# A change to a kernel

A Trainium2 kernel in Tile. Each change is traced through the code before it is run; then its result is given, and at the end why.

## The inputs

The reference program's inputs, by name, type and shape:

~~~text
L0_attn_a_x: float32 [8, 256, 128]
L0_attn_a_Mq: float32 [128, 512]
L0_attn_a_Mk: float32 [128, 512]
L0_attn_a_Mv: float32 [128, 128]
L0_attn_b_wq: float32 [128, 128]
L0_attn_b_w_down: float32 [128, 64]
L0_attn_b_wk_up: float32 [64, 128]
L0_attn_b_wv_up: float32 [64, 128]
L0_attn_b_wo: float32 [128, 128]
L0_ffn_w_gate: float32 [128, 8]
L0_ffn_b_gate: float32 [8]
L0_ffn_W1: float32 [8, 128, 512]
L0_ffn_b1: float32 [8, 512]
L0_ffn_W2: float32 [8, 512, 128]
L0_ffn_b2: float32 [8, 128]
~~~

## The kernel

This version passes the check below. Parts that the changes do not touch are left out, as marked.

~~~python
from contextlib import ExitStack
import concourse.bass as bass
import concourse.tile as tile
from concourse import mybir
from concourse.bass import ts
from concourse.masks import make_identity
from concourse._compat import with_exitstack
F32 = mybir.dt.float32
I32 = mybir.dt.int32
BF16 = mybir.dt.bfloat16
AF = mybir.ActivationFunctionType
ALU = mybir.AluOpType
AX = mybir.AxisListType
P = 128
EPS = 1e-5
PAGE = 32
ROPE_THETA = 10000.0
@with_exitstack
def kernel_body(
    ctx: ExitStack,
    tc: tile.TileContext,
    x: bass.AP,
# ... lines 23 to 41 left out
):
    nc = tc.nc
    B, T, D = x.shape
    E, _, FF = W1.shape
    L = w_down.shape[1]
    KS = 64
    HA = Mq.shape[1] // KS
    NT = 4
    NG = B * T // (NT * P)
    NM = FF // P
    TH = B * T // 2
    NTH = TH // P
    CAP = 192
    NS = E * CAP // P
    const = ctx.enter_context(tc.tile_pool(name="const", bufs=1))
    xp = ctx.enter_context(tc.tile_pool(name="xp", bufs=7))
    ln = ctx.enter_context(tc.tile_pool(name="ln", bufs=2))
    big = ctx.enter_context(tc.tile_pool(name="big", bufs=2))
    mid = ctx.enter_context(tc.tile_pool(name="mid", bufs=2))
    sm = ctx.enter_context(tc.tile_pool(name="sm", bufs=4))
    PSUM = bass.MemoryType.PSUM
    pm = ctx.enter_context(tc.tile_pool(name="pm", bufs=3, space=PSUM))
    ps = ctx.enter_context(tc.tile_pool(name="ps", bufs=2, space=PSUM))
    po = ctx.enter_context(tc.tile_pool(name="po", bufs=1, space=PSUM))
    hbm = ctx.enter_context(tc.tile_pool(name="hbm", bufs=1, space=bass.MemoryType.DRAM))
    def misc(name):
        return pm.tile([P, 512], F32, tag="m", name=name)
    def accum(name):
        return po.tile([P, 512], F32, tag="o", name=name)
    def expert(name):
        return pm.tile([P, 512], F32, tag="m", name=name)
    def two_banks(name):
        return ps.tile([P, 2, 512], F32, tag="s", name=name)
    def new_x(name):
        return xp.tile([P, NT, D], F32, tag="x", name=name)
    x_rows = x.rearrange("b t d -> (b t) d")
    xs = [new_x(f"x_in{g}") for g in range(NG)]
    def load_x(g):
        nc.sync.dma_start(
            xs[g], x_rows[ts(g, NT * P), :].rearrange("(n p) d -> p n d", p=P)
        )
    def const_tile(shape, name, src, eng=None):
        t = const.tile(shape, F32, tag=name, name=name)
        (eng or nc.sync).dma_start(t, src)
        return t
# ... lines 87 to 92 left out
    wg_sb = const_tile([D, E], "wg_sb", w_gate)
    bg_sb = const_tile([P, E], "bg_sb", b_gate.partition_broadcast(P))
    b1_rows = const_tile([E * NM, P], "b1_rows", b1.rearrange("e (m p) -> (e m) p", p=P))
    b2_rows = const_tile([E, D], "b2_rows", b2)
    W1_sb = const.tile([D, E, FF], F32, tag="W1_sb", name="W1_sb")
    W2_sb = const.tile([P, E, NM, D], F32, tag="W2_sb", name="W2_sb")
# ... lines 99 to 110 left out
    b2x = const.tile([P, NS // 3, 3, D], F32, tag="b2x", name="b2x")
    b2_pairs = b2.rearrange("(p two) d -> two p d", two=2)
    nc.sync.dma_start(b2x[:, :, 0, :], b2_pairs[0].partition_broadcast(P))
    nc.sync.dma_start(b2x[0:64, :, 1, :], b2_pairs[0].partition_broadcast(64))
    nc.sync.dma_start(b2x[64:P, :, 1, :], b2_pairs[1].partition_broadcast(64))
    nc.sync.dma_start(b2x[:, :, 2, :], b2_pairs[1].partition_broadcast(P))
    ident = const.tile([P, P], F32, tag="ident", name="ident")
    make_identity(nc, ident)
    ones = const.tile([P, P], F32, tag="ones", name="ones")
    nc.gpsimd.memset(ones, 1.0)
    earlier = const.tile([P, P], F32, tag="earlier", name="earlier")
    nc.gpsimd.affine_select(
        earlier, ones, [[1, P]], ALU.is_gt, 0.0, base=0, channel_multiplier=-1
    )
    zeros = mid.tile([P, 4 * D], F32, tag="u3", name="zeros", bufs=1)
    nc.gpsimd.memset(zeros, 0.0)
    over = const.tile([P, 1], F32, tag="over", name="over")
    nc.gpsimd.memset(over, 0.0)
    neg_half = const.tile([P, NT], F32, tag="neg_half", name="neg_half")
    nc.gpsimd.memset(neg_half, -0.5)
    section = [col[:, r : r + 1] for r in range(4)]
    even_v, odd_v = col[:, 4:5], col[:, 5:6]
    first = col[:, 6:14]
    region = const.tile([P, E], F32, tag="region", name="region")
    nc.vector.tensor_scalar(region, first, -float(TH), float(TH * E), ALU.mult, ALU.add)
    base = const.tile([P, E], F32, tag="base", name="base")
    nc.vector.tensor_scalar(base, first, -float(CAP), float(CAP * E), ALU.mult, ALU.add)
    b1T = const.tile([P, E * NM], F32, tag="b1T", name="b1T")
    b2T = const.tile([P, E], F32, tag="b2T", name="b2T")
    pb = misc("pb")
    nc.tensor.transpose(pb[:, 0 : E * NM], b1_rows, ident[: E * NM, : E * NM])
    nc.tensor.transpose(pb[:, 64 : 64 + E], b2_rows, ident[:E, :E])
    nc.scalar.copy(b1T, pb[:, 0 : E * NM])
    nc.scalar.copy(b2T, pb[:, 64 : 64 + E])
    extra = const.tile([P, 2, 4, T], BF16, tag="extra", name="extra")
    eighth = page[:, 0, T - 1 : T]
    behind = [section[(r + 1) % 4] for r in range(4)]
    mask_q = mid.tile([P, T], F32, tag="u1", name="mask_q", bufs=1)
    mask_k = mid.tile([P, T], F32, tag="u2", name="mask_k", bufs=1)
    nc.vector.scalar_tensor_tensor(
        mask_q, page[:, 0, :], eighth, page[:, 0, :], ALU.mult, ALU.subtract
    )
    nc.vector.tensor_scalar(mask_q, mask_q, -1.0, None, ALU.mult)
# ... lines 154 to 157 left out
    sum_w = const.tile([P, 4, 32], F32, tag="sum_w", name="sum_w")
# ... lines 159 to 161 left out
    vz = [const.tile([P, NT, 4, D], F32, tag=f"vz{k}", name=f"vz{k}") for k in range(2)]
    for k in range(2):
        nc.gpsimd.memset(vz[k], 0.0)
    top = [const.tile([P, 2, P], F32, tag=f"top{b}", name=f"top{b}") for b in range(2)]
    for b in range(2):
        nc.gpsimd.memset(top[b], 0.0)
    def layernorm_T(xt, name, h=None):
        mv = sm.tile([P, NT, 2], F32, tag="mv", name=f"mv_{name}")
        for i in range(NT):
            st = sm.tile([P, 6], F32, tag="st", name=f"st_{name}_{i}")
            nc.vector.bn_stats(st, xt[:, i, :])
            nc.vector.bn_aggr(mv[:, i, :], st)
        rstd = sm.tile([P, NT], F32, tag="rstd", name=f"rstd_{name}")
        ve = sm.tile([P, NT], F32, tag="ve", name=f"ve_{name}")
        nc.vector.tensor_scalar(ve, mv[:, :, 1], EPS, None, ALU.add)
        nc.gpsimd.tensor_tensor(rstd, ve, neg_half, ALU.pow)
        if h is None:
            h = ln.tile([P, NT, D], F32, tag="h", name=f"h_{name}", bufs=1)
        pt = misc(f"pt_{name}")
        for i in range(NT):
            nc.vector.tensor_scalar(
                h[:, i, :], xt[:, i, :], mv[:, i, 0:1], rstd[:, i : i + 1],
                ALU.subtract, ALU.mult,
            )
            nc.tensor.transpose(pt[:, ts(i, P)], h[:, i, :], ident)
        hT = ln.tile([P, NT * P], F32, tag="hT", name=f"hT_{name}")
        nc.scalar.copy(hT, pt)
        return hT
    def add_transposed(xt, yT, name):
        pt = misc(f"pt_{name}")
        for i in range(NT):
            nc.tensor.transpose(pt[:, ts(i, P)], yT[:, ts(i, P)], ident)
        xn = new_x(f"x_{name}")
        nc.vector.tensor_add(
            xn.rearrange("p n d -> p (n d)"), xt.rearrange("p n d -> p (n d)"), pt
        )
        return xn
    def attn_a(g, xt):
        n = f"a{g}"
        hT = layernorm_T(xt, n)
        qT = big.tile([P, HA, HA, 32], F32, tag="q8", name=f"qT_{n}")
        kT = big.tile([P, HA, HA, 32], F32, tag="k8", name=f"kT_{n}")
        for j0 in range(0, HA, 2):
            for w_sb, dst in ((Mq_sb, qT), (Mk_sb, kT)):
# ... lines 206 to 217 left out
                if dst is qT:
                    nc.scalar.mul(dv, src, 1.0 / KS ** 0.5)
                else:
                    nc.vector.tensor_copy(dv, src)
        pv = misc(f"pv_{n}")
        for i in range(NT):
            nc.tensor.matmul(
                pv[:, ts(i, P)], lhsT=hT[:, ts(i, P)], rhs=Mv_sb, start=True, stop=True
            )
        v = mid.tile([P, NT, 2, 4, 16], F32, tag="u1", name=f"v_{n}", bufs=1)
        nc.scalar.copy(v.rearrange("p n c i d -> p (n c i d)"), pv)
        vs = mid.tile([P, 2, NT, 4, 16], F32, tag="u2", name=f"vs_{n}", bufs=1)
        for j in range(4):
            for i in range(4):
                nc.gpsimd.tensor_copy(
                    vs[ts(i, 32), :, :, j, :].rearrange("p c n d -> p n c d"),
                    v[ts(j, 32), :, :, i, :],
                )
        vs_b = vs.rearrange("p c (b n) j d -> p b c (n j d)", b=2)
        HH = HA // 2
        pav = [None]
        def scores(h):
            S = two_banks(f"S_{n}_{h}")
# ... lines 241 to 249 left out
            nmax = sm.tile([P, 2, 2], F32, tag="nmax", name=f"nmax_{n}_{h}")
# ... lines 251 to 253 left out
            ex = mid.tile([P, 2, 2, T], F32, tag="ex", name=f"ex_{n}_{h}", bufs=4)
            den = sm.tile([P, 2, 2], F32, tag="den", name=f"den_{n}_{h}")
# ... lines 256 to 261 left out
            rden = sm.tile([P, 2, 2], F32, tag="rden", name=f"rden_{n}_{h}")
            nc.vector.reciprocal(rden, den)
            vh = mid.tile([P, 2, 2, P], F32, tag="vh", name=f"vh_{n}_{h}")
            nc.gpsimd.tensor_tensor(
                vh, vs_b, rden.unsqueeze(3).to_broadcast([P, 2, 2, P]), ALU.mult
            )
            return ex, vh
        yT = mid.tile([P, 2, T], F32, tag="yT", name=f"yT_{n}", bufs=2)
        def values(h, ex, vh):
            if h % HH == 0:
                pav[0] = accum(f"pav_{n}_{h}").rearrange(
                    "p (b h j t) -> p b h j t", b=2, h=HH, j=2
                )
            for b in range(2):
                for c in range(2):
                    for q in range(4):
                        nc.tensor.matmul(
                            pav[0][ts(q, 32), b, h % HH, :, :],
                            lhsT=vh[:, b, c, ts(q, 32)],
                            rhs=ex[:, b, c, ts(q, 64)],
                            start=(c == 0),
                            stop=(c == 1),
                        )
            if h % HH == HH - 1:
                yv = yT[:, :, ts(h // HH, HH * 32)].rearrange("p b (h t) -> p b h t", t=32)
                tmp = mid.tile([P, 2, HH, 32], F32, tag="rden", name=f"ytmp_{n}_{h}", bufs=1)
                nc.vector.tensor_scalar(tmp, pav[0][:, :, :, 0, :], even_v, None, ALU.mult)
                nc.vector.scalar_tensor_tensor(
                    yv, pav[0][:, :, :, 1, :], odd_v, tmp, ALU.mult, ALU.add
                )
# ... lines 292 to 300 left out
    def ffn_dense(g, xt, n):
        n = f"{n}{g}"
        hT = layernorm_T(xt, n)
        pg = misc(f"pg_{n}")
# ... lines 305 to 308 left out
        def small(name):
            return sm.tile([P, NT, E], F32, tag=name, name=f"{name}_{n}", bufs=2)
        def row(name):
            return sm.tile([P, NT], F32, tag=name, name=f"{name}_{n}", bufs=2)
        def wide(t):
            return t.unsqueeze(2).to_broadcast([P, NT, E])
        def over_tiles(t):
            return t.unsqueeze(1).to_broadcast([P, NT, E])
        lg, d, eq, sc, ex, wt = (small(s) for s in ("lg", "d", "eq", "sc", "gex", "wt"))
        mx, m2, den, pr = (row(s) for s in ("mx", "m2", "gden", "pr"))
# ... lines 319 to 327 left out
        nc.vector.tensor_tensor(eq, sc, wide(m2), ALU.is_equal)
        nc.vector.tensor_reduce(den, ex, AX.X, ALU.add)
        nc.vector.reciprocal(pr, den)
        nc.vector.tensor_tensor(wt, eq, wide(pr), ALU.mult)
        pw = misc(f"pw_{n}")
        for i in range(NT):
            nc.tensor.transpose(pw[:E, ts(i, P)], wt[:, i, :], ident)
        wT = sm.tile([E, NT * P], F32, tag="wT", name=f"wT_{n}", bufs=1)
        nc.scalar.copy(wT, pw[:E, :])
        def hidden(e):
            h1 = big.tile([P, NM, NT * P], F32, tag="q8", name=f"h1_{n}_{e}")
            for m in range(NM):
                H = expert(f"H_{n}_{e}_{m}")
                bias = b1T[:, e * NM + m : e * NM + m + 1]
                nc.tensor.matmul(
                    H, lhsT=W1_sb[:, e, ts(m, P)], rhs=hT, start=True, stop=True
                )
                if m % 2 == 0:
                    nc.scalar.activation(h1[:, m, :], H, AF.Relu, bias=bias)
                else:
                    nc.vector.tensor_scalar(h1[:, m, :], H, bias, 0.0, ALU.add, ALU.max)
            return h1
        acc = mid.tile([P, NT * P], F32, tag="u1", name=f"acc_{n}", bufs=1)
        def project(e, h1):
            pw = misc(f"pwb_{n}_{e}")
            nc.tensor.matmul(pw, lhsT=sel[:, e, :], rhs=wT, start=True, stop=True)
            wb = mid.tile([P, NT * P], F32, tag="u2", name=f"wb_{n}_{e}", bufs=1)
            nc.scalar.copy(wb, pw)
            py = expert(f"py_{n}_{e}")
            for m in range(NM):
                nc.tensor.matmul(
                    py, lhsT=W2_sb[:, e, m, :], rhs=h1[:, m, :],
                    start=(m == 0), stop=(m == NM - 1),
                )
            dst = acc if e == 0 else mid.tile([P, NT * P], F32, tag="vh", name=f"part_{n}_{e}")
            nc.vector.scalar_tensor_tensor(dst, py, b2T[:, e : e + 1], wb, ALU.add, ALU.mult)
            if e:
                nc.gpsimd.tensor_add(acc, acc, dst)
        pending = None
        for e in range(E):
# ... lines 368 to 370 left out
            pending = now
            yield
        project(*pending)
        return add_transposed(xt, acc, n)
    to_expert = [hbm.tile([E, TH, D], F32, tag=f"tx{b}", name=f"tx{b}") for b in range(2)]
    of_expert = [hbm.tile([E * CAP, D], F32, tag=f"ox{b}", name=f"ox{b}") for b in range(2)]
    for b in range(2):
        for e in range(E):
            nc.gpsimd.dma_start(
                to_expert[b][e, 0:CAP, :].rearrange("(p n) d -> p (n d)", p=48),
                zeros[0:48, :],
            )
    def by_tile(buf):
        pairs = buf.rearrange("(p two) c d -> two p c d", two=2)
        def rows(two, lo, hi):
            return pairs[two, :, lo:hi, :].rearrange("p c d -> c p d")
        return (
            (rows(0, 0, P), slice(0, P), 0),
            (rows(0, P, CAP), slice(0, 64), 1),
            (rows(1, 0, 64), slice(64, P), 1),
            (rows(1, 64, CAP), slice(0, P), 2),
        )
    def ffn(half, xt, n):
        n = f"{n}{half}"
        hs = []
        pg = misc(f"pg_{n}")
        for k in range(2):
            h = ln.tile([P, NT, D], F32, tag="hf", name=f"hf_{n}_{k}", bufs=2)
            hT = layernorm_T(xt[k], f"{n}_{k}", h)
            hs.append(h)
            for i in range(NT):
                nc.tensor.matmul(
                    pg[:, ts(k * NT + i, E)], lhsT=hT[:, ts(i, P)], rhs=wg_sb,
                    start=True, stop=True,
                )
            yield
        def small(name):
            return sm.tile([P, NTH, E], F32, tag=f"r{name}", name=f"{name}_{n}", bufs=2)
        def row(name, dt=F32):
            return sm.tile([P, NTH], dt, tag=f"r{name}", name=f"{name}_{n}", bufs=2)
        def wide(t):
            return t.unsqueeze(2).to_broadcast([P, NTH, E])
        def over_tiles(t):
            return t.unsqueeze(1).to_broadcast([P, NTH, E])
        lg, d, eq, sc, ex, rk = (small(s) for s in ("lg", "d", "eq", "sc", "gex", "rk"))
        mx, m2, den, pr, ps_ = (row(s) for s in ("mx", "m2", "gden", "pr", "pos"))
        nc.vector.tensor_tensor(
            lg, pg[:, : NTH * E].rearrange("p (n e) -> p n e", e=E), over_tiles(bg_sb), ALU.add
        )
        nc.vector.tensor_reduce(mx, lg, AX.X, ALU.max)
        nc.vector.tensor_tensor(eq, lg, wide(mx), ALU.is_equal)
        nc.vector.tensor_tensor(sc, eq, over_tiles(first), ALU.mult)
        nc.vector.tensor_reduce(m2, sc, AX.X, ALU.max)
        nc.vector.tensor_tensor(eq, sc, wide(m2), ALU.is_equal)
        before = misc(f"before_{n}")
        nc.tensor.matmul(
            before[:, : NTH * E], lhsT=earlier, rhs=eq.rearrange("p n e -> p (n e)"),
            start=True, stop=False,
        )
        for i in range(NTH - 1):
            nc.tensor.matmul(
                before[:, (i + 1) * E : NTH * E],
                lhsT=ones,
                rhs=eq[:, i : i + 1, :].to_broadcast([P, NTH - 1 - i, E]),
                start=False,
                stop=(i == NTH - 2),
            )
        nc.vector.tensor_tensor(
            rk, before[:, : NTH * E].rearrange("p (n e) -> p n e", e=E), over_tiles(region),
            ALU.add,
        )
        nc.vector.tensor_tensor(rk, rk, eq, ALU.mult)
        nc.vector.tensor_reduce(ps_, rk, AX.X, ALU.add)
        pos = row("posi", I32)
        nc.vector.tensor_scalar(pos, ps_, float(E * TH - 1), None, ALU.min)
        puts = []
        for i in range(NTH):
            put = nc.gpsimd.indirect_dma_start(
                out=to_expert[half].rearrange("e c d -> (e c) d"),
                out_offset=bass.IndirectOffsetOnAxis(ap=pos[:, i : i + 1], axis=0),
                in_=hs[i // NT][:, i % NT, :],
                in_offset=None,
            )
            for other in puts:
                tc.declare_no_dep(put.ins, other.ins, reason="rows of their own")
            puts.append(put)
        yield
        nc.vector.tensor_tensor(d, lg, wide(mx), ALU.subtract)
        nc.scalar.activation(ex, d, AF.Exp)
        nc.vector.tensor_reduce(den, ex, AX.X, ALU.add)
        nc.vector.reciprocal(pr, den)
        before3 = before[:, : NTH * E].rearrange("p (n e) -> p n e", e=E)
        nc.vector.tensor_tensor(rk, before3, eq, ALU.mult)
        nc.vector.tensor_reduce(mx, rk, AX.X, ALU.max)
        nc.vector.tensor_tensor(rk, before3, over_tiles(base), ALU.add)
        nc.vector.tensor_tensor(rk, rk, eq, ALU.mult)
        nc.vector.tensor_reduce(ps_, rk, AX.X, ALU.add)
        pos2 = row("posi2", I32)
        nc.vector.tensor_scalar(pos2, ps_, float(E * CAP - 1), None, ALU.min)
        most = sm.tile([P, 1], F32, tag="most", name=f"most_{n}")
        nc.vector.tensor_reduce(most, mx, AX.X, ALU.max)
        nc.vector.tensor_tensor(over, over, most, ALU.max)
        rows = ln.tile([P, NS // 3, 3, D], F32, tag="rows", name=f"rows_{n}", bufs=2)
        for src, parts, place in by_tile(to_expert[half]):
            nc.sync.dma_start(rows[parts, :, place, :], src)
        yield
        rT = ln.tile([P, NS * P], F32, tag="rT", name=f"rT_{n}", bufs=1)
        flat = rows.rearrange("p a b d -> p (a b) d")
        for q in range(NS // 4):
            pt = misc(f"prt_{n}_{q}")
            for i in range(4):
                nc.tensor.transpose(pt[:, ts(i, P)], flat[:, 4 * q + i, :], ident)
            nc.any.tensor_copy(rT[:, ts(q, 512)], pt)
            yield
        def hidden(e):
            h1 = big.tile([P, NM, CAP], F32, tag="h1r", name=f"h1_{n}_{e}", bufs=3)
            for m2_ in range(NM // 2):
                H = expert(f"H_{n}_{e}_{m2_}")
                for j in range(2):
                    m = 2 * m2_ + j
                    nc.tensor.matmul(
                        H[:, ts(j, CAP)], lhsT=W1_sb[:, e, ts(m, P)],
                        rhs=rT[:, ts(e, CAP)], start=True, stop=True,
                    )
                for j in range(2):
                    m = 2 * m2_ + j
                    bias = b1T[:, e * NM + m : e * NM + m + 1]
                    if m2_ == 0:
                        nc.scalar.activation(h1[:, m, :], H[:, ts(j, CAP)], AF.Relu, bias=bias)
                    else:
                        nc.vector.tensor_scalar(
                            h1[:, m, :], H[:, ts(j, CAP)], bias, 0.0, ALU.add, ALU.max
                        )
            return h1
        ys = ln.tile([P, NS // 3, 3, D], F32, tag="rows", name=f"ys_{n}", bufs=2)
        def project(p, h1s):
            py = expert(f"py_{n}_{p}")
            for two, cols, place in ((0, slice(0, P), 0), (1, slice(64, CAP), 2)):
                for m in range(NM):
                    nc.tensor.matmul(
                        py[:, ts(place, D)], lhsT=h1s[two][:, m, cols],
                        rhs=W2_sb[:, 2 * p + two, m, :],
                        start=(m == 0), stop=(m == NM - 1),
                    )
            for m in range(NM):
                for two, cols in ((0, slice(P, CAP)), (1, slice(0, 64))):
                    nc.tensor.matmul(
                        py[ts(two, 64), ts(1, D)], lhsT=h1s[two][:, m, cols],
                        rhs=W2_sb[:, 2 * p + two, m, :],
                        start=(m == 0), stop=(m == NM - 1),
                    )
            nc.vector.tensor_tensor(
                ys[:, p, :, :], py[:, : 3 * D].rearrange("p (b d) -> p b d", b=3),
                b2x[:, p, :, :], ALU.add,
            )
        pending = None
        for p in range(E // 2):
            h1s = []
            for two in range(2):
                h1s.append(hidden(2 * p + two))
                if pending and two == 0:
                    project(*pending)
                yield
            pending = (p, h1s)
        project(*pending)
        nc.sync.dma_start(
            of_expert[half].rearrange("(t p) d -> p t d", p=P), ys.rearrange("p a b d -> p (a b) d")
        )
        yield
        yg = ln.tile([P, NTH, D], F32, tag="yg", name=f"yg_{n}", bufs=1)
        out_x = [new_x(f"x_{n}_{k}") for k in range(2)]
        for i in range(NTH):
            nc.gpsimd.indirect_dma_start(
                out=yg[:, i, :],
                out_offset=None,
                in_=of_expert[half],
                in_offset=bass.IndirectOffsetOnAxis(ap=pos2[:, i : i + 1], axis=0),
            )
            nc.vector.scalar_tensor_tensor(
                out_x[i // NT][:, i % NT, :], yg[:, i, :], pr[:, i : i + 1],
                xt[i // NT][:, i % NT, :], ALU.mult, ALU.add,
            )
        return out_x
    DH = 8
    def project_b(g, xt):
        n = f"b{g}"
        hT = layernorm_T(xt, n)
        def projected(name, lhs, rhs):
            p = misc(f"p{name}_{n}")
            for i in range(NT):
                nc.tensor.matmul(
                    p[:, ts(i, P)], lhsT=lhs[:, ts(i, P)], rhs=rhs, start=True, stop=True
                )
            return p
        def rotated(p, w, name):
            t1 = mid.tile([P, 2, 2 * D], F32, tag="u1", name=f"rt1_{name}_{n}", bufs=1)
            t2 = mid.tile([P, 2, D, 2], F32, tag="u2", name=f"rt2_{name}_{n}", bufs=1)
            nc.vector.tensor_tensor(
                t1, p.rearrange("p (b c) -> p b c", b=2),
                rope[:, 2 * w : 2 * w + 1, :].to_broadcast([P, 2, 2 * D]), ALU.mult,
            )
            p2 = p.rearrange("p (b c y) -> p b c y", b=2, y=2)
            s2 = rope[:, 2 * w + 1, :].rearrange("p (c y) -> p c y", y=2)
            for y in range(2):
                nc.vector.tensor_tensor(
                    t2[:, :, :, y], p2[:, :, :, 1 - y],
                    s2[:, :, y].unsqueeze(1).to_broadcast([P, 2, D]), ALU.mult,
                )
            rt = mid.tile([P, NT, D], F32, tag="u3", name=f"rt_{name}_{n}", bufs=1)
            nc.gpsimd.tensor_add(
                rt.rearrange("p n d -> p (n d)"),
                t1.rearrange("p b c -> p (b c)"),
                t2.rearrange("p b c y -> p (b c y)"),
            )
            pt = misc(f"prt_{name}_{n}")
            for i in range(NT):
                nc.tensor.transpose(pt[:, ts(i, P)], rt[:, i, :], ident)
            xT = big.tile([P, 4, 2, T], F32, tag=("q8", "k8")[w], name=f"{name}T_{n}")
            for r in range(4):
                nc.vector.scalar_tensor_tensor(
                    xT[:, r, :, :], pt.rearrange("p (b t) -> p b t", b=2), section[r],
                    extra[:, w, r : r + 1, :].to_broadcast([P, 2, T]), ALU.mult, ALU.add,
                )
            return xT
        qT = rotated(projected("q", hT, wq_sb), 0, "q")
        pl = misc(f"pl_{n}")
        nc.tensor.matmul(pl[:L, :], lhsT=wd_sb, rhs=hT, start=True, stop=True)
        latT = mid.tile([L, NT * P], F32, tag="vh", name=f"latT_{n}")
        nc.scalar.copy(latT, pl[:L, :])
        kT = rotated(projected("k", latT, wk_sb), 1, "k")
        pv = projected("v", latT, wv_sb).rearrange(
            "p (n g r d) -> p n g r d", n=NT, r=4, d=DH
        )
        for r in range(4):
            nc.scalar.copy(
                vz[g % 2][:, :, r, :].rearrange("p n (g r d) -> p n g r d", r=4, d=DH)[
                    :, :, :, r, :
                ],
                pv[:, :, :, r, :],
            )
        yT = mid.tile([P, 2, T], F32, tag="yT", name=f"yT_{n}", bufs=2)
        return qT, kT, vz[g % 2], yT
    def attn_b(groups, xts):
        n = f"b{groups[0]}"
        parts = [None] * len(groups)
        entries = [(k, b) for k in range(len(groups)) for b in range(2)]
        def largest(at, r, gp):
            (k, b), S = entries[at], two_banks(f"S_{n}_{at}_{r}_{gp}")
            qT, kT = parts[k][:2]
# ... lines 620 to 639 left out
        def exps(at, q2, r, gp, got):
# ... lines 641 to 654 left out
            def after():
                ex = mid.tile(
                    [P, 2, 3 * P], F32, tag="ex", name=f"bex_{n}_{at}_{r}_{gp}", bufs=4
                )
                nc.scalar.activation(ex, S[:, :, 0 : 3 * P], AF.Exp)
                got[gp] = ex
            return product, after
        def side_by_side(*pairs):
            for wide in (True, False):
                for gg in range(2):
                    for product, _ in pairs:
                        product(gg, wide)
            for _, after in pairs:
                after()
        def lowered(at):
# ... lines 670 to 674 left out
            q2 = big.tile([P, 4, T], F32, tag="q2", name=f"q2_{n}_{at}", bufs=1)
# ... lines 676 to 679 left out
            return q2
        def values(at, acc, r, exs):
            k, b = entries[at]
            vk = parts[k][2]
            for to0 in (0, T):
                for c, to, of in ((0, slice(to0, to0 + T), slice(0, T)),
                                  (1, slice(to0 + P, to0 + T), slice(T, 3 * P))):
                    for gg in range(4):
                        lhsT = sum_w[:, r, :] if to0 else vk[:, 2 * b + c, r, ts(gg, 32)]
                        nc.tensor.matmul(
                            acc[ts(gg, 32), to], lhsT=lhsT, rhs=exs[gg // 2][:, gg % 2, of],
                            start=(r == 0 and to0 == 0 and c == 0),
                            stop=(r == 3 and to0 == T and c == 1),
                            skip_group_check=True,
                        )
        def finish(at, acc):
            k, b = entries[at]
            rden = mid.tile([P, T], F32, tag="rden", name=f"rden_{n}_{at}", bufs=1)
            nc.vector.reciprocal(rden, acc[:, T : 2 * T])
            nc.vector.tensor_tensor(parts[k][3][:, b, :], acc[:, 0:T], rden, ALU.mult)
# ... lines 700 to 711 left out
        parts[0] = project_b(groups[0], xts[0])
        yield
        for r in range(4):
            side_by_side(*(largest(0, r, gp) for gp in range(2)))
            yield
        out_x = []
        for at, (k, b) in enumerate(entries):
            q2 = lowered(at)
            if b == 0 and k + 1 < len(groups):
                parts[k + 1] = project_b(groups[k + 1], xts[k + 1])
                yield
            acc = accum(f"acc_{n}_{at}")
            pending = None
            for r in range(4):
                got = [None, None]
                if at + 1 < len(entries):
                    for gp in range(2):
                        side_by_side(
# ... lines 730 to 743 left out
    out_rows = out.rearrange("b t d -> (b t) d")
    def store(g):
        nc.sync.dma_start(
            out_rows[ts(g, NT * P), :].rearrange("(n p) d -> p n d", p=P), xs[g]
        )
    def together(*stages):
        running = [[0.0, 1.0 / n, gs, gen] for gs, n, gen in stages]
        while running:
            stage = min(running, key=lambda r: r[0])
            stage[0] += stage[1]
            try:
                next(stage[3])
            except StopIteration as done:
                got = done.value if isinstance(done.value, list) else [done.value]
                for g, t in zip(stage[2], got):
                    xs[g] = t
                running.remove(stage)
    def chain(*gens):
        got = []
        for gen in gens:
            got.append((yield from gen))
        return got
    def halves(k):
        return [2 * k, 2 * k + 1]
    def a_of(k):
        return (halves(k), 18, chain(*(attn_a(g, xs[g]) for g in halves(k))))
    def b_of(k):
        return (halves(k), 44, attn_b(halves(k), [xs[g] for g in halves(k)]))
    def f_of(k, n):
        return (halves(k), 17, ffn(k, [xs[g] for g in halves(k)], n))
    together(a_of(0))
    together(a_of(1), f_of(0, "f"))
    together(b_of(0), f_of(1, "f"))
    together(b_of(1), f_of(0, "e"))
    for g in halves(0):
        store(g)
    together(f_of(1, "e"))
    for g in halves(1):
        store(g)
    pov = misc("pov")
    nc.tensor.transpose(pov[0:1, 0:P], over, ident)
    most = sm.tile([1, 1], F32, tag="most1", name="most1")
    nc.vector.tensor_reduce(most, pov[0:1, 0:P], AX.X, ALU.max)
    flag = sm.tile([1, 1], I32, tag="flag", name="flag")
    nc.vector.tensor_scalar(flag, most, CAP - 0.5, None, ALU.is_gt)
    many = nc.values_load(flag[0:1, 0:1], min_val=0, max_val=1)
    with tc.If(many != 0):
        xs[:] = [new_x(f"x_again{g}") for g in range(NG)]
        sel = ln.tile([E, E, P], F32, tag="yg", name="sel", bufs=1)
        nc.sync.dma_start(sel, c_sel)
        for g in range(NG):
            load_x(g)
        for g in range(NG):
            together(([g], 1, attn_a(g, xs[g])))
            together(([g], 1, ffn_dense(g, xs[g], "F")))
            together(([g], 1, attn_b([g], [xs[g]])))
            together(([g], 1, ffn_dense(g, xs[g], "E")))
            store(g)
_INS = [
# ... lines 803 to 806 left out
_OUTS = [((8, 256, 128), "float32")]
def _constants():
    import numpy as np
    T, D, HB, E = 256, 128, 16, 8
    DH = D // HB
# ... lines 812 to 814 left out
    c = np.tile(np.repeat(cos, 2, axis=1), (1, HB))
    s = np.tile(np.stack([-sin, sin], axis=-1).reshape(T, DH), (1, HB))
# ... lines 817 to 830 left out
    sel = np.repeat(np.eye(E)[:, :, None], P, axis=2)
# ... lines 832 to 835 left out
def kernel(**inputs):
# ... lines 837 to 844 left out
    for name, a in {**given, **_constants()}.items():
        arrays[f"in_{name}_dram"] = a
        args.append(nc.dram_tensor(f"in_{name}_dram", a.shape, _mybir.dt.from_np(a.dtype), kind="ExternalInput").ap())
    for i, (shape, dtype) in enumerate(_OUTS):
        dt = _mybir.dt.from_np(_np.dtype(dtype))
        args.append(nc.dram_tensor(f"out_{i}_dram", shape, dt, kind="ExternalOutput").ap())
# ... lines 851 to 853 left out
    got = tuple(r.results[0][f"out_{i}_dram"] for i in range(len(_OUTS)))
    return got[0]
~~~

## The check

Each version is built for the chip and then run in the instruction-level simulator with its race detector on. The run must end, and the outputs must be finite and agree with the reference within bounds. A version can fail by a data race, a semaphore race, a deadlock, NaN or inf, wrong values, a read of memory that it has not written, or a refusal by the build. The simulator fills memory that was never written with NaN and refuses most reads of bytes that still belong to an earlier tile. Tile gives a tile its slot at its first write; tiles of one tag take their slots in the order in which the code first writes them, while other ready work may be reordered; a deadlock over slots is found when the kernel is built. The race detector takes semaphore waits and drains, with what follows from them, as order. Queue order serves between TensorE's matmuls and transposes, except in the row-tile case below; on another engine it does not order a compute instruction's write after an earlier compute instruction's read, whatever the distance. It also counts as data races, when nothing orders them, two engines on one PSUM bank and 32-partition quadrant, reads included; two matmuls from different row tiles of one tiling mode into one bank and quadrant; and two Pool instructions in which different Q7 cores both read or both write the same 16 partitions, the cores being counted from each operand's start partition. A wait on an engine's compute instruction covers its earlier compute instructions. Most reads of SBUF or PSUM bytes last written under another tensor's name are refused, padding included.

## Change 1, to the kernel above

~~~diff
--- before.py
+++ after.py
@@ -49,25 +49,23 @@
     NT = 4
     NG = B * T // (NT * P)
     NM = FF // P
-    TH = B * T // 2
-    NTH = TH // P
-    CAP = 192
-    NS = E * CAP // P
+    TG = NT * P
+    CAP = P
     const = ctx.enter_context(tc.tile_pool(name="const", bufs=1))
-    xp = ctx.enter_context(tc.tile_pool(name="xp", bufs=7))
+    xp = ctx.enter_context(tc.tile_pool(name="xp", bufs=8))
     ln = ctx.enter_context(tc.tile_pool(name="ln", bufs=2))
     big = ctx.enter_context(tc.tile_pool(name="big", bufs=2))
     mid = ctx.enter_context(tc.tile_pool(name="mid", bufs=2))
     sm = ctx.enter_context(tc.tile_pool(name="sm", bufs=4))
     PSUM = bass.MemoryType.PSUM
-    pm = ctx.enter_context(tc.tile_pool(name="pm", bufs=3, space=PSUM))
+    pm = ctx.enter_context(tc.tile_pool(name="pm", bufs=2, space=PSUM))
     ps = ctx.enter_context(tc.tile_pool(name="ps", bufs=2, space=PSUM))
     po = ctx.enter_context(tc.tile_pool(name="po", bufs=1, space=PSUM))
     hbm = ctx.enter_context(tc.tile_pool(name="hbm", bufs=1, space=bass.MemoryType.DRAM))
     def misc(name):
         return pm.tile([P, 512], F32, tag="m", name=name)
-    def accum(name):
-        return po.tile([P, 512], F32, tag="o", name=name)
+    def accum(name, tag):
+        return po.tile([P, 512], F32, tag=tag, name=name)
     def expert(name):
         return pm.tile([P, 512], F32, tag="m", name=name)
     def two_banks(name):
@@ -108,12 +106,8 @@
     wo_sb = const_tile([D, D], "wo_sb", wo)
     rope = const_tile([P, 4, 2 * D], "rope", c_rope)
     page = const_tile([P, 2, T], "page", c_page)
-    b2x = const.tile([P, NS // 3, 3, D], F32, tag="b2x", name="b2x")
-    b2_pairs = b2.rearrange("(p two) d -> two p d", two=2)
-    nc.sync.dma_start(b2x[:, :, 0, :], b2_pairs[0].partition_broadcast(P))
-    nc.sync.dma_start(b2x[0:64, :, 1, :], b2_pairs[0].partition_broadcast(64))
-    nc.sync.dma_start(b2x[64:P, :, 1, :], b2_pairs[1].partition_broadcast(64))
-    nc.sync.dma_start(b2x[:, :, 2, :], b2_pairs[1].partition_broadcast(P))
+    b2x = const.tile([P, E, D], F32, tag="b2x", name="b2x")
+    nc.sync.dma_start(b2x, b2.partition_broadcast(P))
     ident = const.tile([P, P], F32, tag="ident", name="ident")
     make_identity(nc, ident)
     ones = const.tile([P, P], F32, tag="ones", name="ones")
@@ -122,7 +116,7 @@
     nc.gpsimd.affine_select(
         earlier, ones, [[1, P]], ALU.is_gt, 0.0, base=0, channel_multiplier=-1
     )
-    zeros = mid.tile([P, 4 * D], F32, tag="u3", name="zeros", bufs=1)
+    zeros = mid.tile([P, D], F32, tag="u3", name="zeros", bufs=1)
     nc.gpsimd.memset(zeros, 0.0)
     over = const.tile([P, 1], F32, tag="over", name="over")
     nc.gpsimd.memset(over, 0.0)
@@ -132,16 +126,18 @@
     even_v, odd_v = col[:, 4:5], col[:, 5:6]
     first = col[:, 6:14]
     region = const.tile([P, E], F32, tag="region", name="region")
-    nc.vector.tensor_scalar(region, first, -float(TH), float(TH * E), ALU.mult, ALU.add)
+    nc.vector.tensor_scalar(region, first, -float(TG), float(TG * E), ALU.mult, ALU.add)
     base = const.tile([P, E], F32, tag="base", name="base")
     nc.vector.tensor_scalar(base, first, -float(CAP), float(CAP * E), ALU.mult, ALU.add)
     b1T = const.tile([P, E * NM], F32, tag="b1T", name="b1T")
     b2T = const.tile([P, E], F32, tag="b2T", name="b2T")
+    nb1T = const.tile([P, E * NM], F32, tag="nb1T", name="nb1T")
     pb = misc("pb")
     nc.tensor.transpose(pb[:, 0 : E * NM], b1_rows, ident[: E * NM, : E * NM])
     nc.tensor.transpose(pb[:, 64 : 64 + E], b2_rows, ident[:E, :E])
     nc.scalar.copy(b1T, pb[:, 0 : E * NM])
     nc.scalar.copy(b2T, pb[:, 64 : 64 + E])
+    nc.vector.tensor_scalar(nb1T, b1T, -1.0, None, ALU.mult)
     extra = const.tile([P, 2, 4, T], BF16, tag="extra", name="extra")
     eighth = page[:, 0, T - 1 : T]
     behind = [section[(r + 1) % 4] for r in range(4)]
@@ -224,9 +220,9 @@
             nc.tensor.matmul(
                 pv[:, ts(i, P)], lhsT=hT[:, ts(i, P)], rhs=Mv_sb, start=True, stop=True
             )
-        v = mid.tile([P, NT, 2, 4, 16], F32, tag="u1", name=f"v_{n}", bufs=1)
+        v = mid.tile([P, NT, 2, 4, 16], F32, tag="va", name=f"v_{n}", bufs=1)
         nc.scalar.copy(v.rearrange("p n c i d -> p (n c i d)"), pv)
-        vs = mid.tile([P, 2, NT, 4, 16], F32, tag="u2", name=f"vs_{n}", bufs=1)
+        vs = mid.tile([P, 2, NT, 4, 16], F32, tag="vs", name=f"vs_{n}", bufs=1)
         for j in range(4):
             for i in range(4):
                 nc.gpsimd.tensor_copy(
@@ -269,7 +265,7 @@
         yT = mid.tile([P, 2, T], F32, tag="yT", name=f"yT_{n}", bufs=2)
         def values(h, ex, vh):
             if h % HH == 0:
-                pav[0] = accum(f"pav_{n}_{h}").rearrange(
+                pav[0] = accum(f"pav_{n}_{h}", "oa").rearrange(
                     "p (b h j t) -> p b h j t", b=2, h=HH, j=2
                 )
             for b in range(2):
@@ -332,7 +328,7 @@
         pw = misc(f"pw_{n}")
         for i in range(NT):
             nc.tensor.transpose(pw[:E, ts(i, P)], wt[:, i, :], ident)
-        wT = sm.tile([E, NT * P], F32, tag="wT", name=f"wT_{n}", bufs=1)
+        wT = mid.tile([E, NT * P], F32, tag="va", name=f"wT_{n}", bufs=1)
         nc.scalar.copy(wT, pw[:E, :])
         def hidden(e):
             h1 = big.tile([P, NM, NT * P], F32, tag="q8", name=f"h1_{n}_{e}")
@@ -372,50 +368,52 @@
             yield
         project(*pending)
         return add_transposed(xt, acc, n)
-    to_expert = [hbm.tile([E, TH, D], F32, tag=f"tx{b}", name=f"tx{b}") for b in range(2)]
-    of_expert = [hbm.tile([E * CAP, D], F32, tag=f"ox{b}", name=f"ox{b}") for b in range(2)]
-    for b in range(2):
-        for e in range(E):
-            nc.gpsimd.dma_start(
-                to_expert[b][e, 0:CAP, :].rearrange("(p n) d -> p (n d)", p=48),
-                zeros[0:48, :],
-            )
-    def by_tile(buf):
-        pairs = buf.rearrange("(p two) c d -> two p c d", two=2)
-        def rows(two, lo, hi):
-            return pairs[two, :, lo:hi, :].rearrange("p c d -> c p d")
-        return (
-            (rows(0, 0, P), slice(0, P), 0),
-            (rows(0, P, CAP), slice(0, 64), 1),
-            (rows(1, 0, 64), slice(64, P), 1),
-            (rows(1, 64, CAP), slice(0, P), 2),
+    to_expert = [hbm.tile([E, TG, D], F32, tag=f"tx{b}", name=f"tx{b}") for b in range(4)]
+    of_expert = [hbm.tile([E * CAP, D], F32, tag=f"ox{b}", name=f"ox{b}") for b in range(4)]
+    for b in range(4):
+        nc.sync.dma_start(
+            to_expert[b][:, 0:CAP, :].rearrange("e c d -> c e d"),
+            zeros.unsqueeze(1).to_broadcast([P, E, D]),
         )
-    def ffn(half, xt, n):
-        n = f"{n}{half}"
-        hs = []
+    def on_vector(e):
+        return e % 2 == 1
+    def second_biases():
+        for k in range(E // 4):
+            pc = misc(f"pc_{k}")
+            for i in range(4):
+                e = 4 * k + i
+                for m in range(NM):
+                    c = e * NM + m
+                    nc.tensor.matmul(
+                        pc[:, ts(i, D)], lhsT=b1T[:, c : c + 1].to_broadcast([P, P]),
+                        rhs=W2_sb[:, e, m, :], start=(m == 0), stop=(m == NM - 1),
+                    )
+                if on_vector(e):
+                    nc.vector.tensor_tensor(
+                        b2x[:, e, :], b2x[:, e, :], pc[:, ts(i, D)], ALU.add
+                    )
+    def ffn(g, xt, n):
+        buf = 2 * (n == "e") + g % 2
+        n = f"{n}{g}"
+        h = ln.tile([P, NT, D], F32, tag="hf", name=f"hf_{n}", bufs=2)
+        hT = layernorm_T(xt, n, h)
         pg = misc(f"pg_{n}")
-        for k in range(2):
-            h = ln.tile([P, NT, D], F32, tag="hf", name=f"hf_{n}_{k}", bufs=2)
-            hT = layernorm_T(xt[k], f"{n}_{k}", h)
-            hs.append(h)
-            for i in range(NT):
-                nc.tensor.matmul(
-                    pg[:, ts(k * NT + i, E)], lhsT=hT[:, ts(i, P)], rhs=wg_sb,
-                    start=True, stop=True,
-                )
-            yield
+        for i in range(NT):
+            nc.tensor.matmul(
+                pg[:, ts(i, E)], lhsT=hT[:, ts(i, P)], rhs=wg_sb, start=True, stop=True
+            )
         def small(name):
-            return sm.tile([P, NTH, E], F32, tag=f"r{name}", name=f"{name}_{n}", bufs=2)
+            return sm.tile([P, NT, E], F32, tag=f"r{name}", name=f"{name}_{n}", bufs=2)
         def row(name, dt=F32):
-            return sm.tile([P, NTH], dt, tag=f"r{name}", name=f"{name}_{n}", bufs=2)
+            return sm.tile([P, NT], dt, tag=f"r{name}", name=f"{name}_{n}", bufs=2)
         def wide(t):
-            return t.unsqueeze(2).to_broadcast([P, NTH, E])
+            return t.unsqueeze(2).to_broadcast([P, NT, E])
         def over_tiles(t):
-            return t.unsqueeze(1).to_broadcast([P, NTH, E])
+            return t.unsqueeze(1).to_broadcast([P, NT, E])
         lg, d, eq, sc, ex, rk = (small(s) for s in ("lg", "d", "eq", "sc", "gex", "rk"))
         mx, m2, den, pr, ps_ = (row(s) for s in ("mx", "m2", "gden", "pr", "pos"))
         nc.vector.tensor_tensor(
-            lg, pg[:, : NTH * E].rearrange("p (n e) -> p n e", e=E), over_tiles(bg_sb), ALU.add
+            lg, pg[:, : NT * E].rearrange("p (n e) -> p n e", e=E), over_tiles(bg_sb), ALU.add
         )
         nc.vector.tensor_reduce(mx, lg, AX.X, ALU.max)
         nc.vector.tensor_tensor(eq, lg, wide(mx), ALU.is_equal)
@@ -424,45 +422,49 @@
         nc.vector.tensor_tensor(eq, sc, wide(m2), ALU.is_equal)
         before = misc(f"before_{n}")
         nc.tensor.matmul(
-            before[:, : NTH * E], lhsT=earlier, rhs=eq.rearrange("p n e -> p (n e)"),
+            before[:, : NT * E], lhsT=earlier, rhs=eq.rearrange("p n e -> p (n e)"),
             start=True, stop=False,
         )
-        for i in range(NTH - 1):
+        for i in range(NT - 1):
             nc.tensor.matmul(
-                before[:, (i + 1) * E : NTH * E],
+                before[:, (i + 1) * E : NT * E],
                 lhsT=ones,
-                rhs=eq[:, i : i + 1, :].to_broadcast([P, NTH - 1 - i, E]),
+                rhs=eq[:, i : i + 1, :].to_broadcast([P, NT - 1 - i, E]),
                 start=False,
-                stop=(i == NTH - 2),
-            )
-        nc.vector.tensor_tensor(
-            rk, before[:, : NTH * E].rearrange("p (n e) -> p n e", e=E), over_tiles(region),
-            ALU.add,
-        )
+                stop=(i == NT - 2),
+            )
+        rank = small("rank")
+        nc.vector.tensor_copy(rank, before[:, : NT * E].rearrange("p (n e) -> p n e", e=E))
+        nc.vector.tensor_tensor(rk, rank, over_tiles(region), ALU.add)
         nc.vector.tensor_tensor(rk, rk, eq, ALU.mult)
         nc.vector.tensor_reduce(ps_, rk, AX.X, ALU.add)
         pos = row("posi", I32)
-        nc.vector.tensor_scalar(pos, ps_, float(E * TH - 1), None, ALU.min)
+        nc.vector.tensor_scalar(pos, ps_, float(E * TG - 1), None, ALU.min)
         puts = []
-        for i in range(NTH):
+        for i in range(NT):
             put = nc.gpsimd.indirect_dma_start(
-                out=to_expert[half].rearrange("e c d -> (e c) d"),
+                out=to_expert[buf].rearrange("e c d -> (e c) d"),
                 out_offset=bass.IndirectOffsetOnAxis(ap=pos[:, i : i + 1], axis=0),
-                in_=hs[i // NT][:, i % NT, :],
+                in_=h[:, i, :],
                 in_offset=None,
             )
             for other in puts:
                 tc.declare_no_dep(put.ins, other.ins, reason="rows of their own")
             puts.append(put)
+        rows = ln.tile([P, E, D], F32, tag="rows", name=f"rows_{n}", bufs=3)
+        for k in range(2):
+            half = slice(k * E // 2, (k + 1) * E // 2)
+            nc.sync.dma_start(
+                rows[:, half, :], to_expert[buf][half, 0:CAP, :].rearrange("e c d -> c e d")
+            )
         yield
         nc.vector.tensor_tensor(d, lg, wide(mx), ALU.subtract)
         nc.scalar.activation(ex, d, AF.Exp)
         nc.vector.tensor_reduce(den, ex, AX.X, ALU.add)
         nc.vector.reciprocal(pr, den)
-        before3 = before[:, : NTH * E].rearrange("p (n e) -> p n e", e=E)
-        nc.vector.tensor_tensor(rk, before3, eq, ALU.mult)
+        nc.vector.tensor_tensor(rk, rank, eq, ALU.mult)
         nc.vector.tensor_reduce(mx, rk, AX.X, ALU.max)
-        nc.vector.tensor_tensor(rk, before3, over_tiles(base), ALU.add)
+        nc.vector.tensor_tensor(rk, rank, over_tiles(base), ALU.add)
         nc.vector.tensor_tensor(rk, rk, eq, ALU.mult)
         nc.vector.tensor_reduce(ps_, rk, AX.X, ALU.add)
         pos2 = row("posi2", I32)
@@ -470,87 +472,81 @@
         most = sm.tile([P, 1], F32, tag="most", name=f"most_{n}")
         nc.vector.tensor_reduce(most, mx, AX.X, ALU.max)
         nc.vector.tensor_tensor(over, over, most, ALU.max)
-        rows = ln.tile([P, NS // 3, 3, D], F32, tag="rows", name=f"rows_{n}", bufs=2)
-        for src, parts, place in by_tile(to_expert[half]):
-            nc.sync.dma_start(rows[parts, :, place, :], src)
         yield
-        rT = ln.tile([P, NS * P], F32, tag="rT", name=f"rT_{n}", bufs=1)
-        flat = rows.rearrange("p a b d -> p (a b) d")
-        for q in range(NS // 4):
-            pt = misc(f"prt_{n}_{q}")
+        rT = ln.tile([P, E * CAP], F32, tag="rT", name=f"rT_{n}", bufs=2)
+        ys = ln.tile([P, E, D], F32, tag="rows", name=f"ys_{n}", bufs=3)
+        def turned(k):
+            pt = misc(f"prt_{n}_{k}")
             for i in range(4):
-                nc.tensor.transpose(pt[:, ts(i, P)], flat[:, 4 * q + i, :], ident)
-            nc.any.tensor_copy(rT[:, ts(q, 512)], pt)
-            yield
+                nc.tensor.transpose(pt[:, ts(i, P)], rows[:, 4 * k + i, :], ident)
+            nc.any.tensor_copy(rT[:, ts(k, 512)], pt)
         def hidden(e):
-            h1 = big.tile([P, NM, CAP], F32, tag="h1r", name=f"h1_{n}_{e}", bufs=3)
-            for m2_ in range(NM // 2):
-                H = expert(f"H_{n}_{e}_{m2_}")
-                for j in range(2):
-                    m = 2 * m2_ + j
-                    nc.tensor.matmul(
-                        H[:, ts(j, CAP)], lhsT=W1_sb[:, e, ts(m, P)],
-                        rhs=rT[:, ts(e, CAP)], start=True, stop=True,
-                    )
-                for j in range(2):
-                    m = 2 * m2_ + j
-                    bias = b1T[:, e * NM + m : e * NM + m + 1]
-                    if m2_ == 0:
-                        nc.scalar.activation(h1[:, m, :], H[:, ts(j, CAP)], AF.Relu, bias=bias)
-                    else:
-                        nc.vector.tensor_scalar(
-                            h1[:, m, :], H[:, ts(j, CAP)], bias, 0.0, ALU.add, ALU.max
-                        )
+            h1 = big.tile([P, NM, CAP], F32, tag="h1r", name=f"h1_{n}_{e}", bufs=4)
+            H = expert(f"H_{n}_{e}")
+            for m in range(NM):
+                nc.tensor.matmul(
+                    H[:, ts(m, CAP)], lhsT=W1_sb[:, e, ts(m, P)],
+                    rhs=rT[:, ts(e, CAP)], start=True, stop=True,
+                )
+            if on_vector(e):
+                nc.vector.tensor_tensor(
+                    h1, H.rearrange("p (m c) -> p m c", m=NM),
+                    nb1T[:, ts(e, NM)].unsqueeze(2).to_broadcast([P, NM, CAP]), ALU.max,
+                )
+            else:
+                for m in range(NM):
+                    c = e * NM + m
+                    nc.scalar.activation(
+                        h1[:, m, :], H[:, ts(m, CAP)], AF.Relu, bias=b1T[:, c : c + 1]
+                    )
             return h1
-        ys = ln.tile([P, NS // 3, 3, D], F32, tag="rows", name=f"ys_{n}", bufs=2)
         def project(p, h1s):
             py = expert(f"py_{n}_{p}")
-            for two, cols, place in ((0, slice(0, P), 0), (1, slice(64, CAP), 2)):
+            for two in range(2):
                 for m in range(NM):
                     nc.tensor.matmul(
-                        py[:, ts(place, D)], lhsT=h1s[two][:, m, cols],
+                        py[:, ts(two, D)], lhsT=h1s[two][:, m, :],
                         rhs=W2_sb[:, 2 * p + two, m, :],
                         start=(m == 0), stop=(m == NM - 1),
                     )
-            for m in range(NM):
-                for two, cols in ((0, slice(P, CAP)), (1, slice(0, 64))):
-                    nc.tensor.matmul(
-                        py[ts(two, 64), ts(1, D)], lhsT=h1s[two][:, m, cols],
-                        rhs=W2_sb[:, 2 * p + two, m, :],
-                        start=(m == 0), stop=(m == NM - 1),
-                    )
+            pair = slice(2 * p, 2 * p + 2)
             nc.vector.tensor_tensor(
-                ys[:, p, :, :], py[:, : 3 * D].rearrange("p (b d) -> p b d", b=3),
-                b2x[:, p, :, :], ALU.add,
-            )
+                ys[:, pair, :], py[:, : 2 * D].rearrange("p (b d) -> p b d", b=2),
+                b2x[:, pair, :], ALU.add,
+            )
+            if p % 2:
+                half = slice(2 * p - 2, 2 * p + 2)
+                nc.sync.dma_start(
+                    of_expert[buf].rearrange("(e p) d -> p e d", p=P)[:, half, :],
+                    ys[:, half, :],
+                )
+        turned(0)
         pending = None
         for p in range(E // 2):
             h1s = []
             for two in range(2):
                 h1s.append(hidden(2 * p + two))
+                if p == 0 and two == 0:
+                    turned(1)
                 if pending and two == 0:
                     project(*pending)
                 yield
             pending = (p, h1s)
         project(*pending)
-        nc.sync.dma_start(
-            of_expert[half].rearrange("(t p) d -> p t d", p=P), ys.rearrange("p a b d -> p (a b) d")
-        )
         yield
-        yg = ln.tile([P, NTH, D], F32, tag="yg", name=f"yg_{n}", bufs=1)
-        out_x = [new_x(f"x_{n}_{k}") for k in range(2)]
-        for i in range(NTH):
+        yg = ln.tile([P, NT, D], F32, tag="yg", name=f"yg_{n}", bufs=1)
+        xn = new_x(f"x_{n}")
+        for i in range(NT):
             nc.gpsimd.indirect_dma_start(
                 out=yg[:, i, :],
                 out_offset=None,
-                in_=of_expert[half],
+                in_=of_expert[buf],
                 in_offset=bass.IndirectOffsetOnAxis(ap=pos2[:, i : i + 1], axis=0),
             )
             nc.vector.scalar_tensor_tensor(
-                out_x[i // NT][:, i % NT, :], yg[:, i, :], pr[:, i : i + 1],
-                xt[i // NT][:, i % NT, :], ALU.mult, ALU.add,
-            )
-        return out_x
+                xn[:, i, :], yg[:, i, :], pr[:, i : i + 1], xt[:, i, :], ALU.mult, ALU.add
+            )
+        return xn
     DH = 8
     def project_b(g, xt):
         n = f"b{g}"
@@ -720,7 +716,7 @@
             if b == 0 and k + 1 < len(groups):
                 parts[k + 1] = project_b(groups[k + 1], xts[k + 1])
                 yield
-            acc = accum(f"acc_{n}_{at}")
+            acc = accum(f"acc_{n}_{at}", "ob")
             pending = None
             for r in range(4):
                 got = [None, None]
@@ -758,28 +754,27 @@
                 for g, t in zip(stage[2], got):
                     xs[g] = t
                 running.remove(stage)
-    def chain(*gens):
-        got = []
-        for gen in gens:
-            got.append((yield from gen))
-        return got
-    def halves(k):
-        return [2 * k, 2 * k + 1]
-    def a_of(k):
-        return (halves(k), 18, chain(*(attn_a(g, xs[g]) for g in halves(k))))
-    def b_of(k):
-        return (halves(k), 44, attn_b(halves(k), [xs[g] for g in halves(k)]))
-    def f_of(k, n):
-        return (halves(k), 17, ffn(k, [xs[g] for g in halves(k)], n))
-    together(a_of(0))
-    together(a_of(1), f_of(0, "f"))
-    together(b_of(0), f_of(1, "f"))
-    together(b_of(1), f_of(0, "e"))
-    for g in halves(0):
-        store(g)
-    together(f_of(1, "e"))
-    for g in halves(1):
-        store(g)
+    def a_of(g):
+        return ([g], 8, attn_a(g, xs[g]))
+    def b_of(g):
+        return ([g], 21, attn_b([g], [xs[g]]))
+    def f_of(g, n):
+        return ([g], 11, ffn(g, xs[g], n))
+    for step in range(NG + 3):
+        stages = []
+        if 0 <= step - 2 < NG:
+            stages.append(b_of(step - 2))
+        if step < NG:
+            stages.append(a_of(step))
+        if 0 <= step - 1 < NG:
+            stages.append(f_of(step - 1, "f"))
+        if step - 3 >= 0:
+            stages.append(f_of(step - 3, "e"))
+        together(*stages)
+        if step == 0:
+            second_biases()
+        if step - 3 >= 0:
+            store(step - 3)
     pov = misc("pov")
     nc.tensor.transpose(pov[0:1, 0:P], over, ident)
     most = sm.tile([1, 1], F32, tag="most1", name="most1")
@@ -789,7 +784,7 @@
     many = nc.values_load(flag[0:1, 0:1], min_val=0, max_val=1)
     with tc.If(many != 0):
         xs[:] = [new_x(f"x_again{g}") for g in range(NG)]
-        sel = ln.tile([E, E, P], F32, tag="yg", name="sel", bufs=1)
+        sel = ln.tile([E, E, P], F32, tag="rT", name="sel", bufs=2)
         nc.sync.dma_start(sel, c_sel)
         for g in range(NG):
             load_x(g)
~~~

### Trace

1. Hunks in order.
- Constants: `TG = 512`, `CAP = 128` replace TH, NTH, CAP 192 and NS. `xp` goes to 8, `pm` to 2, and `accum` takes a tag.
- `b2x` becomes [P, E, D] with one DMA. `zeros` becomes [P, D]; `region` and `base` use TG and CAP; `nb1T` is new.
- attn_a: `v` and `vs` move to tags "va" and "vs"; its accumulator is "oa". Dense `wT` moves to "va".
- Four `to_expert` and four `of_expert` buffers, zero fill from sync, and new `second_biases`.
- `ffn` works per group: `rank` copied to SBUF, rows loaded early, `rT` 2 bufs, "rows" 3 bufs, `h1r` 4 bufs, odd experts use `max` with `nb1T`, `ys` stored by halves.
- attn_b's accumulator is "ob". The driver becomes a four-stage pipeline. `sel` moves to "rT".

2. PSUM. Before: pm 3 + ps 2×2 + po 1 = 8 banks. After: pm 2 + ps 4 + po "oa" 1 + "ob" 1 = 8. It fits exactly.

3. SBUF, bytes per partition, with D=128, NT=4, NM=4. (NM=4 fits `H[:, ts(m, CAP)]` in 512 columns and tag "q8", where h1 then matches the 8 KiB of `xT`.)
- b2x 6144 to 4096: −2048. nb1T +128. xp +2048. va and vs +4096. sm wT −2048.
- rank 2×128: +256. Six small tags 2×256 to 2×128: −1536.
- rows 2×6144 to 3×4096: 0. rT 6144 to 2×4096: +2048. yg 4096 to 2048 (sel left it): −2048. h1r 3×3072 to 4×2048: −1024.
- Sum −128, with padding and row tags aside. No meaningful growth.

4. Bias algebra. Odd experts write `max(H, -b1)`, and relu(H+b1) = max(H, −b1) + b1. The missing term is the sum over ff of b1·W2. `second_biases` uses lhsT = b1T column c broadcast to [P, P] and rhs = W2_sb[:, e, m, :], so every output row holds sum_k b1[k]·W2[k, d], summed over m. It is added to b2x only `if on_vector(e)`, the same predicate `hidden` uses. Even experts keep the activation with bias. For k=0, e=0..3; for k=1, e=4..7. Each b2x row is adjusted once, since the call is under `step == 0`, before the first ffn at step 1. Dense uses b2T and b1T, both untouched.

5. Is `pc` safe with several groups in one bank? `start=(m == 0)` for i=1 clears bits over the bank, but group 0 is complete and data stays, as the Trainium skill's PSUM page states. VectorE reads slice 1 while TensorE would write slice 2 in the same bank: both are accesses of one tile `pc`, and Tile's bank tracker serializes two engines on a bank of one tensor. `pc` slices for even e are never read, which harms nothing.

6. Operands. The `max` has one PSUM tensor (H as [P,4,128]) and one SBUF tensor with a step-0 inner dim, both from partition 0. That is within the limit of one PSUM tensor input for VectorE. `nb1T` is written from b1T before any reader. `lhsT` with a zero column step is fp32; nothing printed limits it, and the range given in the Trainium skill for fast weight load excludes fp32. Everything written to PSUM is fp32.

7. Routing. NG = 2048/512 = 4. `buf = 2 * (n == "e") + g % 2` is evaluated before `n` is rebound, so f uses 0,1 and e uses 2,3. `before`: first matmul covers 32 columns; i=0 covers 8..32 with rhs 3×8; i=2 covers 24..32 with stop. Positions are TG·e + rank with rank<512, distinct. `rows` reads 0:CAP of each expert, all zero-filled by the 128×8×128 DMA, so nothing unwritten is read. At g=2 leftover rows from g=0 are finite and not gathered by any token. Overflow: the greatest rank is compared with 127.5; rank 128 triggers the dense path, so an unbalanced group is recomputed.

8. Puts. Does the zero fill moving to sync leave puts 1..3 unordered, since `declare_no_dep` drops edges among puts? Edges are dropped only against earlier puts. The GpSimd sequencer waits for the fill before issuing put 0, and each later put keeps its own dependency on the fill. For g=2, put 0 overlaps both half reads of g=0 and waits for them in the same way. The rows reads follow four undropped writes; the dropped pairs are only put to put.

9. of_expert. p=1 stores experts 0..4 (exclusive), p=3 stores 4..8, each after the two adds of its half. The gather names all of `of_expert[buf]` and so depends on both stores. `pos2` at most 1023 is in bounds.

10. Does the pipeline deadlock on slots? Step 3 runs b1, a3, f2, e0 together.
- x: four current plus four outputs = 8 slots.
- q8, k8: one for a, one for b, and holders from step 2 are wholly traced. yT likewise 2.
- u1, u2, u3: now only project_b, within one segment. `vs` lives across yields under its own tag. "oa" and "ob" keep the two long-lived accumulators apart.
- Small ffn tags: two stages, two buffers.
- rows: rows_f2, rows_e0, then ys_f2 in the third. ys_e0 needs a fourth; rows_f2 was last read in `turned(1)`, traced earlier. Closed.

11. h1r is tighter. At a yield each ffn may hold a pending pair, 2+2=4. The next `hidden(2p)` wants a fifth while `project(*pending)` follows in code. H takes one "m" slot and waits for h1. py is the next "m" tile and takes the second slot; its matmuls read only the pending pair, and its add needs a ys slot, free by step 10. Nothing there depends on the blocked h1, and ready work may be reordered, so the pair is released and h1 proceeds. For p=0 there is no pending pair, and the peak is 3.

12. "ex" with 4 buffers: b pending 2, a pending 1, b new 2 makes five. `values` for the old pair needs neither a new ex nor an S tile, and "ob" is b's own, so it can run and free slots. "vh": a's pending one and latT fit two.

13. pm at 2. `before` used to span a yield; `tensor_copy(rank, before...)` now ends it in its segment. `pg`, `pt`, projected/rotated and py/H each need at most two at once. Unseen lines of attn_a, lowered, close and ffn_dense may hold "m" tiles; not guessed at.

14. Driver. `together` wraps a lone return as a list; attn_b returns a list of one, the form the dense path already builds. Every stage reads a different group of xs, finished in the preceding step, except that `a_of` reads the group as loaded. `store(step - 3)` follows e. `sel` and `wT` share tags with tiles fully consumed before them.

15. Weighing. No certain fault was found. The riskiest new access is the fifth h1r tile with two "m" banks, closed by `project(*pending)` needing only one bank and finished inputs. Remaining risk lies in slot behaviour through the unseen attention lines. The forecast is that it passes.

Verdict before the run: it passes the check (chance of passing: 77 in 100).

### Result

The version passed the check. It also gave the right result on a Trainium2 chip.

## Why change 1 passed

A near version deadlocked:

~~~text
DeadlockException: Deadlock detected!
Tile rT_e0_2821 (needed by I-2828, BassInstAnyTensorCopy from kernel.py::481) is waiting for a slot of tag 'rT' of pool 'ln' (bufs=1); all of that tag's slots are held by rT_f2_2797.
If the tiles on a line above must be live at the same time, raise bufs= for their tag or give some of them another tag.
  line 845, in kernel: with _tile.TileContext(nc) as tc:
~~~

From that version to this one (the hunks that bear on the fault; 8 others are left out):

~~~diff
--- before.py
+++ after.py
@@ -451,9 +452,9 @@
                 tc.declare_no_dep(put.ins, other.ins, reason="rows of their own")
             puts.append(put)
-        rows = ln.tile([P, E, D], F32, tag="rows", name=f"rows_{n}", bufs=2)
+        rows = ln.tile([P, E, D], F32, tag="rows", name=f"rows_{n}", bufs=3)
         for k in range(2):
             half = slice(k * E // 2, (k + 1) * E // 2)
             nc.sync.dma_start(
-                rows[:, half, :], to_expert[g % 2][half, 0:CAP, :].rearrange("e c d -> c e d")
+                rows[:, half, :], to_expert[buf][half, 0:CAP, :].rearrange("e c d -> c e d")
             )
         yield
@@ -473,6 +474,6 @@
         nc.vector.tensor_tensor(over, over, most, ALU.max)
         yield
-        rT = ln.tile([P, E * CAP], F32, tag="rT", name=f"rT_{n}", bufs=1)
-        ys = ln.tile([P, E, D], F32, tag="ys", name=f"ys_{n}", bufs=1)
+        rT = ln.tile([P, E * CAP], F32, tag="rT", name=f"rT_{n}", bufs=2)
+        ys = ln.tile([P, E, D], F32, tag="rows", name=f"ys_{n}", bufs=3)
         def turned(k):
             pt = misc(f"prt_{n}_{k}")
~~~

Step 3 of the driver runs `b_of(1)`, `a_of(3)`, `f_of(2, "f")` and `f_of(0, "e")` together. Each `ffn` writes `rT` in `turned` and reads it in every later `hidden(e)`, across several yields. So `rT_f2` is still needed by later code when `turned(0)` of e0 first writes `rT_e0`.

The line that keeps this right is `tag="rT", name=f"rT_{n}", bufs=2`. The near version has `bufs=1`. Its message names exactly this pair: `rT_e0_2821` waits for the only slot, "held by rT_f2_2797".

The message does not print the rest of the cycle. Likely the remaining `hidden` calls of f2 need "m" and "h1r" tiles that come, in code order, after tiles of e0 that themselves wait for `rT_e0`. First writes within a tag keep code order, so f2 cannot finish reading and release its slot. That order rule comes from the statement of the check, the pair from the message, and the overlap from the code.

`ys` and `rows` also live across yields. The same hunk moves `ys` from a single slot of its own to "rows", which the hunk before raises to `bufs=3`. Whether the old single `ys` slot would have deadlocked too was not run.

The trace in hindsight. The forecast was right. Step 10 comes nearest to the fault: it asks the right question, at the right driver step, and closes the "rows" tag. It never tests "rT", the tag the near version deadlocked on. Only step 3 counts "2×4096" bytes, as space.

No step that the verdict needs is false. The byte terms do add to −128. The peak of 3 that step 11 gives for p=0 bounds only `hidden(0)`: once both `ffn` stages have called `hidden(1)` they hold four "h1r" tiles, which still fits `bufs=4`.

Step 12 rests on left-out lines for the pending tiles of both attentions, and step 14 on the unseen return of `attn_b`. The pass settles the doubts about slots in steps 10 to 13 for the build, and the chip run agrees.

To carry over. When generator stages are newly overlapped, list every tile that stays live across a `yield`, count how many tiles of each tag the stages hold together at the fullest step, and compare that with `bufs`, naming each tag rather than a sample.
